# A change to a kernel

A Trainium2 kernel in raw Bass. Each change is traced through the code before it is run; then its result is given, and at the end why.

## The inputs

From the reference program:

~~~python
kernel_name = 'mk_recurrent_d2_jaxref_r8_f5a789'
~~~

The reference program's inputs, by name, type and shape:

~~~text
L0_attn_hidden_states: float32 [8, 1024, 128]
L0_attn_in_proj_w: float32 [512, 128]
L0_attn_conv_w: float32 [256, 4]
L0_attn_conv_b: float32 [256]
L0_attn_x_proj_w: float32 [96, 256]
L0_attn_dt_proj_w: float32 [256, 64]
L0_attn_dt_proj_b: float32 [256]
L0_attn_A_log: float32 [256, 16]
L0_attn_D: float32 [256]
L0_attn_out_proj_w: float32 [128, 256]
L0_ffn_expert_sel: float32 [16, 128]
L0_ffn_keys: float32 [16, 128, 32]
L0_ffn_values: float32 [16, 32, 128]
L0_ffn_route_scale: float32 [1]
L1_attn_W_left: float32 [256, 128]
L1_attn_conv_w: float32 [256, 1, 4]
L1_attn_conv_b: float32 [256]
L1_attn_W_delta: float32 [256, 256]
L1_attn_b_delta: float32 [256]
L1_attn_W_B: float32 [16, 256]
L1_attn_W_C: float32 [16, 256]
L1_attn_A_log: float32 [16]
L1_attn_W_right: float32 [256, 128]
L1_attn_ln_g: float32 [256]
L1_attn_ln_b: float32 [256]
L1_attn_W_out: float32 [128, 256]
L1_ffn_gate_w: float32 [8, 128]
L1_ffn_gate_b: float32 [8]
L1_ffn_expert_bias: float32 [8]
L1_ffn_w1: float32 [8, 128, 512]
L1_ffn_b1: float32 [8, 512]
L1_ffn_w2: float32 [8, 512, 128]
L1_ffn_b2: float32 [8, 128]
~~~

## The kernel

This version passes the check below. Parts that the changes do not touch are left out, as marked.

~~~python
from contextlib import ExitStack
import concourse.bass as bass
from concourse import mybir
ALU = mybir.AluOpType
ACT = mybir.ActivationFunctionType
AX = mybir.AxisListType
F32 = mybir.dt.float32
I32 = mybir.dt.int32
BF16 = mybir.dt.bfloat16
EXP_LN = "natural_log_exp_and_others"
P = 128
SEQS, LEN, DM = 8, 1024, 128
CH = 2
HALF = LEN // 2
TILES = LEN // P
NS = 16
UNITS = 2 * NS
TAPS = 4
RANK = 64
E0, K0, EH = 16, 4, 32
E1, FF = 8, 512
FB = FF // P
BLOCKS = LEN // P + E1 - 1
R_LAG = 3
SENTINEL = 3.0e38
EPS = 1e-5
LN_ERROR = 4e-9
LOG=[]
def at_least(eng, sem, value):
    if isinstance(value, int) and value <= 0:
        return
    eng.wait_ge(sem, value)
def build(nc, T, out):
    ctx = ExitStack()
    with ctx:
        def sb(name, shape, dt=F32):
            return ctx.enter_context(nc.sbuf_tensor(name, shape, dt))
        def pb(name):
            return ctx.enter_context(nc.psum_tensor(name, [P, 512], F32))
        def sem(name):
            return ctx.enter_context(nc.semaphore(name))
# ... lines 42 to 51 left out
        A = [sb(f"A{l}", [P, CH, NS]) for l in range(2)]
# ... lines 53 to 68 left out
        before = sb("before", [P, P], BF16)
        ones = sb("ones", [P, P], BF16)
        tile_sizes = sb("tile_sizes", [P, E1, E1])
        tile_numbers = sb("tile_numbers", [P, BLOCKS, E1])
        idle = sb("idle", [P, 2])
        small = sb("small", [P, 4, 2 * NS])
# ... lines 75 to 112 left out
        onehot = sb("onehot", [P, TILES, E1], BF16)
        marks = sb("marks", [P, BLOCKS, E1])
        ones_e = sb("ones_e", [P, E1])
        zeros = block_y[0]
        blocks_of = sb("blocks_of", [P, E1])
        block_end = sb("block_end", [P, E1])
        first_slot = sb("first_slot", [P, E1])
        place = sb("place", [P, TILES, E1])
        place_sum = sb("place_sum", [P, TILES])
        expert_f = sb("expert_f", [P, BLOCKS])
        slot_of = [sb(f"slot_of{j}", [P, TILES], I32) for j in range(2)]
        block_expert = [sb(f"block_expert{j}", [P, BLOCKS], I32) for j in range(2)]
        decay = [sb(f"decay{j}", [P, CH, HALF]) for j in range(4)]
        inject = [sb(f"inject{j}", [P, CH, HALF]) for j in range(2)]
# ... lines 127 to 139 left out
        side_ps = [pb(f"side_ps{j}") for j in range(3)]
        loaded = sem("loaded")
        prep = sem("prep")
        prep_act = sem("prep_act")
        prep_pe = sem("prep_pe")
# ... lines 145 to 150 left out
        slots_ready, experts_ready = sem("slots_ready"), sem("experts_ready")
        zeroed, scattered, gathered = sem("zeroed"), sem("scattered"), sem("gathered")
        stored = sem("stored")
        b_ready, c_ready = sem("b_ready"), sem("c_ready")
        c_copied = sem("c_copied")
# ... lines 156 to 170 left out
        gate_step0, gate_step1 = sem("gate_step0"), sem("gate_step1")
        g_ready = sem("g_ready")
        silu_ready = sem("silu_ready")
        dt_low_ready = sem("dt_low_ready")
        hi_ready, mid_ready, mid_copied = sem("hi_ready"), sem("mid_ready"), sem("mid_copied")
        lo_ready = sem("lo_ready")
        sp_act, sp_dve = sem("sp_act"), sem("sp_dve")
        u_ready, u_rest = sem("u_ready"), sem("u_rest")
        back_step1, back_done = sem("back_step1"), sem("back_done")
        back_act = sem("back_act")
        FRONT = [
            [(4, "tr0", 0), (4, "tr1", 1), (5, "x00", 0), (5, "x01", 1), (5, "logits", 2), (6, "x10", 0), (6, "x11", 1),
             (7, "z00", 0), (7, "z01", 1), (7, "z10", 2), (8, "z11", 0)]
            + [(9 + j, f"score{j}", 0) for j in range(TILES)] + [(10 + j, f"turn{j}", 1) for j in range(TILES)]
            + [(11, "values0", 2), (15, "values1", 2)],
            [(4, "tr0", 0), (4, "tr1", 1), (8, "x00", 0), (8, "x01", 1), (9, "logits", 2), (10, "x10", 0), (10, "x11", 1)] + [(12, "ranks", 0),
             (15, "z00", 0), (15, "z01", 2), (16, "z10", 0), (16, "z11", 2)],
        ]
        FRONT[0] += [(19, "proj0", 0), (19, "proj1", 1), (22, "dt00", 2), (22, "dt01", 0), (25, "dt10", 1), (25, "dt11", 2)]
        FRONT[1] += [(21, "proj0", 2), (21, "proj1", 0), (23, "dt00", 1), (23, "dt01", 0), (26, "dt10", 0), (26, "dt11", 2)]
        BACK = [
            [(8, "out0", 1), (8, "out1", 2)],
            [(5, "turned0", 2), (5, "turned1", 0), (7, "turned2", 0), (7, "turned3", 2), (11, "out0", 2), (11, "out1", 0)],
        ]
        BLOCK = []
        for i in range(BLOCKS):
            BLOCK += [(2 * i, 2, f"T{i}", 2 if 2 * i == 20 else 1), (2 * i + 1, 2, f"H{i}", 1),
                      (2 * i + 2, 2, f"Y{i}", 1 if 2 * i + 2 == 22 else 2)]
        def layer_at(seq):
            return None if seq < 0 or seq >= 2 * SEQS else int(seq >= SEQS)
        def uses(like):
            b, f = layer_at(like - 1), layer_at(like + 1)
            U = [(k, 0, n, j) for k, n, j in (BACK[b] if b is not None else [])] \
                + [(k, 1, n, j) for k, n, j in (FRONT[f] if f is not None else [])]
            U += BLOCK if layer_at(like) == 1 else []
            return [(n, j) for k, _, n, j in sorted(U, key=lambda v: (v[0], v[1], v[1] == 2 and v[2][0] == "T"))]
        BANKS = {like: [[n for n, b in uses(like) if b == j] for j in range(3)] for like in range(-1, 2 * SEQS + 1)}
        BEFORE = {like: [sum(len(BANKS[m][j]) for m in range(-1, like)) for j in range(3)] for like in BANKS}
        def use(B, name):
            g, like = B
            j = [j for j in range(3) if name in BANKS[like][j]][0]
            n = BEFORE[like][j] + BANKS[like][j].index(name) + 1
            return j, n + (0 if isinstance(g, int) else (g - like) * len(BANKS[like][j]))
        def fill(pe, B, name):
            j, count = use(B, name)
            LOG.append((B[1],name,j))
            at_least(pe, free[j], count - 1)
            return side_ps[j], full[j]
        def taken(eng, B, name):
            j, count = use(B, name)
            eng.wait_ge(free[j], count)
        def take(eng, B, name):
            j, count = use(B, name)
            eng.wait_ge(full[j], count)
            return side_ps[j], free[j]
        def wait_apart(dve, sem, value):
            dve.wait_ge(sem, value)
            dve.tensor_copy(idle[:, 1:2], idle[:, 0:1])
        block = ctx.enter_context(nc.Block())
        N_LOADS = 0
        plain = [(ident, "ident"), (part_rows, "part_rows"), (in_w, "in_w"), (conv_w[0], "conv_w0"),
                 (conv_w[1], "conv_w1"), (conv_b[0], "conv_b0"), (conv_b[1], "conv_b1"), (x_w, "x_w"),
                 (dt_w, "dt_w"), (dt_b[0], "dt_b0"), (dt_b[1], "dt_b1"), (A[0], "A_log0"), (skip_d, "skip_d"),
                 (out_w[0], "out_w0"), (out_w[1], "out_w1"), (sel_w, "sel_w"), (keys, "keys"), (values, "values"),
                 (delta_w, "delta_w"), (bc_w, "bc_w"), (ln_g, "ln_g"),
                 (ln_b, "ln_b"), (gate_w, "gate_w"), (before, "before"), (ones, "ones")]
        spreads = [(route, "route", 1), (gate_b, "gate_b", E1), (expert_bias, "expert_bias", E1)]
        N_LOADS = 16 * (len(plain) + len(spreads) + 1)
        N_LOADS += 16 * 3
        x_src = [T["x"], x1_dram]
        x_dst = [x1_dram, out]
        def rows(ap, s):
            return ap.rearrange("(s j p) d -> s p j d", s=SEQS, p=P)[bass.ds(s, 1)].rearrange("a p j d -> p (a j) d")
        LAST_BACK = 19
        def sp_load_x(sp, layer, s, g):
            at_least(sp, u_ready, g)
            sp.dma_start(x_tok[:, :, :], rows(x_src[layer], s)).then_inc(x_in, 16)
        def sp_back(sp, layer, s, g, k):
            if k == 1:
                sp.wait_ge(stored, 16 * (g + 2))
                sp.dma_start(x_back[:, :, :], rows(x_src[layer], s)).then_inc(x_back_in, 16)
            if k == (12, 19)[layer]:
                sp.wait_ge(back_done, g + 1)
                sp.dma_start(rows(x_dst[layer], s), x_back[:, :, :]).then_inc(stored, 16)
        PER_BODY = [(BLOCKS + 1) // 2, BLOCKS // 2]
        def block_count(s, i):
            return PER_BODY[i % 2] * s + i // 2 + 1
        def sp_load_block(sp, B, s, par, i):
            j = i % 2
            if i == 0:
                sp.wait_ge(scattered, 16 * TILES * (s + 1))
            sp.dma_start(block_x[j][:, :], T[f"sorted_x{par}"][i * P:(i + 1) * P, :]).then_inc(block_in[j], 16)
            e = sp.value_load(block_expert[par][0:1, i:i + 1], min_val=0, max_val=E1 - 1)
            sp.dma_start(expert[j][:, :], T["experts"][bass.ds(e, 1)].rearrange("a p n -> p (a n)"))\
                .then_inc(expert_in[j], 16)
        def sp_blocks(sp, B, s, par, k):
            i = k // 2
            if k % 2 == 0 and 1 <= i <= BLOCKS:
                taken(sp, B, f"Y{i - 1}")
                sp.dma_start(T[f"sorted_y{par}"][(i - 1) * P:i * P, :], block_y[(i - 1) % 2][:, :])\
                    .then_inc(block_out[(i - 1) % 2], 16)
            if k % 2 == 0 and i + 1 < BLOCKS:
                sp_load_block(sp, B, s, par, i + 1)
        def pe_blocks(pe, B, s, k):
            i = k // 2
            if k % 2 == 0:
                if 1 <= i <= BLOCKS:
                    n = i - 1
                    taken(pe, B, f"H{n}")
# ... lines 280 to 283 left out
                    mm.then_inc(done, 1)
                if i < BLOCKS:
                    pe.wait_ge(block_in[i % 2], 16 * block_count(s, i))
                    bank, done = fill(pe, B, f"T{i}")
                    pe.transpose(bank[:, 0:P], block_x[i % 2][:, :], ident[:, :]).then_inc(done, 1)
            elif i < BLOCKS:
                pe.wait_ge(expert_in[i % 2], 16 * block_count(s, i))
                taken(pe, B, f"T{i}")
# ... lines 292 to 296 left out
        def act_blocks(act, B, s, k):
            i = k // 2
            if i >= BLOCKS:
                return
            if k % 2 == 0:
# ... lines 302 to 311 left out
        def dve_blocks(dve, B, s, k):
            i = k // 2 - 1
            if k % 2 == 0 and 0 <= i < BLOCKS:
                at_least(dve, block_out[i % 2], 16 * (block_count(s, i) - 1))
                bank, done = take(dve, B, f"Y{i}")
                dve.tensor_tensor(block_y[i % 2][:, :], bank[:, 0:DM], expert[i % 2][:, 2 * FF + FB:2 * FF + FB + DM],
                                  ALU.add).then_inc(done, 1)
        S_SCATTER, B_GATHER = 16, 1
        def pool_waits(pool, front, back, k):
            if front is not None and k == S_SCATTER:
                s = front
                pool.wait_ge(experts_ready, s + 1)
                pool.wait_ge(zeroed, 16 * 2 * (BLOCKS - 1))
                for j in range(2):
                    at_least(pool, block_in[j], 16 * PER_BODY[j] * (s - 1))
            if back is not None and k == B_GATHER:
                for j in range(2):
                    pool.wait_ge(block_out[j], 16 * PER_BODY[j] * (back + 1))
        def pool_indirect(pool, front, back, par, k):
            if front is not None and S_SCATTER <= k < S_SCATTER + TILES // 2:
                for n in range(2):
                    j = 2 * (k - S_SCATTER) + n
                    pool.indirect_dma_start(T[f"sorted_x{par}"], bass.IndirectOffsetOnAxis(slot_of[par][:, j:j + 1], 0),
                                            xn[:, j, :], None).then_inc(scattered, 16)
            if back is not None and B_GATHER <= k < B_GATHER + TILES // 2:
                for n in range(2):
                    j = 2 * (k - B_GATHER) + n
                    pool.indirect_dma_start(g_tok[par][:, j, :], None, T[f"sorted_y{par}"],
                                            bass.IndirectOffsetOnAxis(slot_of[par][:, j:j + 1], 0)).then_inc(gathered, 16)
        S_LOAD, S_STATS, S_RSTD, S_NORM, S_TURN = 0, 1, 2, 3, 4
        S_CONV, S_X = (10, 12), ((5, 6), (8, 10))
        S_GATE = (6, 10)
        S_Z, S_SILU, S_PROJ, S_REST, S_SP, S_U = (7, 15), (18, 20), (19, 21), (21, 22), (22, 23), (29, 30)
        S_FFN = 9
        def sp_front(sp, B, layer, s, g, q, k):
            if k == S_LOAD:
                sp_load_x(sp, layer, s, g)
            if layer == 1 and k == UNITS - 1:
                sp_load_block(sp, B, s, q, 0)
        def pe_front(pe, B, layer, s, g, q, k):
            if k == S_TURN:
                pe.wait_ge(ln_step, 3 * g + 3)
                for n in range(2):
                    bank, done = fill(pe, B, f"tr{n}")
                    for j in range(4):
                        mm = pe.transpose(bank[:, j * P:(j + 1) * P], xn[:, 4 * n + j, :], ident[:, :])
                    mm.then_inc(done, 1)
            w = in_w if layer == 0 else side_w
            for c in range(CH):
                if k == S_X[layer][c]:
                    if c == 0:
                        taken(pe, B, "tr0")
                        taken(pe, B, "tr1")
                    for t in range(2):
# ... lines 366 to 374 left out
            for c in range(CH):
                for t in range(2):
                    if k == S_Z[layer] + (c + t == 2 or (layer == 1 and c == 1)):
                        bank, done = fill(pe, B, f"z{c}{t}")
                        pe.matmul(bank[:, :], w[:, (CH + c) * P:(CH + c + 1) * P], xnT[:, t * HALF:(t + 1) * HALF],
# ... lines 380 to 403 left out
            if layer == 1 and k == 12:
# ... lines 405 to 408 left out
                for j in range(TILES - 1):
                    n = TILES - 1 - j
                    pe.matmul(bank[:, (j + 1) * E1:TILES * E1], ones[:, :],
                              onehot[:, j, :].unsqueeze(1).to_broadcast([P, n, E1]), start=False, stop=(n == 1))
                for j in range(TILES):
                    mm = pe.matmul(bank[:, TILES * E1:(TILES + 1) * E1], ones[:, :], onehot[:, j, :],
                                   start=(j == 0), stop=(j == TILES - 1))
                mm.then_inc(done, 1)
            if k == S_PROJ[layer]:
                pe.wait_ge(silu_ready, g + 1)
                v, n = ((x_w, RANK + 2 * NS), (bc_w, 2 * NS))[layer]
                for t in range(2):
# ... lines 421 to 424 left out
                    mm.then_inc(done, 1)
            if k in (S_SP[layer], S_SP[layer] + 3):
                c = (k - S_SP[layer]) // 3
                if layer == 0:
                    pe.wait_ge(dt_low_ready, 2 * s + 2)
# ... lines 430 to 440 left out
        def value_read(eng, B, s, j):
            if j % 4 == 3:
                take(eng, B, f"values{j // 4}")
            else:
                eng.wait_ge(value_done, 3 * (TILES // 4) * s + 3 * (j // 4) + j % 4 + 1)
        def act_front(act, B, layer, s, g, q, k):
# ... lines 447 to 467 left out
            if layer == 0:
# ... lines 469 to 475 left out
                if 0 <= j < TILES and j % 4 == 3:
# ... lines 477 to 480 left out
                    act.activation(g_tok[q][:, j0:j0 + 4, :], bank[:, :].rearrange("p (j d) -> p j d", d=DM),
                                   ACT.Copy).then_inc(done, 1)
            if k == S_REST[layer] + 1:
                for t in range(2):
                    cols = slice(t * HALF, (t + 1) * HALF)
# ... lines 486 to 488 left out
                    act.activation(parts[q][2 * NS:4 * NS, cols], mid[q][:, cols], ACT.Copy).then_inc(mid_copied, 1)
            if k in (S_SP[layer], S_SP[layer] + 3):
                c = (k - S_SP[layer]) // 3
                n = 4 * (CH * g + c)
# ... lines 493 to 501 left out
            if k in (S_SP[layer] + 1, S_SP[layer] + 4):
# ... lines 503 to 509 left out
                act.activation(dt[q][:, c, :], sp_e[c], ACT.Copy, bias=1.0).then_inc(sp_act, 1)
            if k in (S_SP[layer] + 2, S_SP[layer] + 5):
                c = (k - S_SP[layer] - 2) // 3
                n = 4 * (CH * g + c)
                if c == 0:
# ... lines 515 to 517 left out
                if layer == 0:
                    act.activation(sp_q[c], sp_e[c], ACT.Square, scale=0.5 ** 0.5).then_inc(square_ready, 1)
            if k == S_Z[layer]:
                if layer == 0:
                    at_least(act, evac, 2 * (g - 1))
# ... lines 523 to 526 left out
                nc.scalar.preload_act_table_set(EXP_LN)
            if k == S_SILU[layer]:
                act.wait_ge(conv_step, 8 * g + 8)
                for c in range(CH):
                    i = act.activation(xl[q][:, c, :], xl[q][:, c, :], ACT.Silu, bias=conv_b[layer][:, c:c + 1])
                i.then_inc(silu_ready, 1)
                nc.scalar.preload_act_table_set(EXP_LN)
            if k == S_PROJ[layer]:
                r = RANK if layer == 0 else 0
                for t in range(2):
# ... lines 537 to 543 left out
        def dve_front(dve, B, layer, s, g, q, k):
# ... lines 545 to 561 left out
            if S_CONV[layer] <= k < S_CONV[layer] + 2 * TAPS:
# ... lines 563 to 565 left out
                if tap == 0:
                    taken(dve, B, f"x{c}0")
                    taken(dve, B, f"x{c}1")
                    if layer_at(B[1] - 1) == 1:
                        for n in range(2):
                            j, cnt = use(B, f"out{n}")
# ... lines 572 to 589 left out
            if layer == 0 and k == S_GATE[0] + 1:
# ... lines 591 to 608 left out
                dve.tensor_tensor(share[:, :, :], share[:, :, :],
                                  share_sum[:, :].unsqueeze(2).to_broadcast([P, TILES, E0]), ALU.mult).then_inc(gate_step0, 1)
            if layer == 0 and S_FFN <= k < S_FFN + TILES:
                j = k - S_FFN
# ... lines 613 to 618 left out
                dve.scalar_tensor_tensor(scored[j % 2].rearrange("p (e h) -> p e h", h=EH),
                                         bank[:, :].rearrange("p (e h) -> p e h", h=EH), 0.0,
                                         share[:, j, :].unsqueeze(2).to_broadcast([P, E0, EH]),
                                         ALU.max, ALU.mult).then_inc(done, 1)
            if layer == 1 and k == S_GATE[1]:
# ... lines 624 to 626 left out
                dve.tensor_tensor(logits, bank[:, 0:TILES * E1].rearrange("p (j e) -> p j e", e=E1),
                                  gate_b[:, :].unsqueeze(1).to_broadcast([P, TILES, E1]), ALU.add).then_inc(done, 1)
                taken(dve, B, "logits")
                dve.tensor_tensor(logits, logits,
                                  expert_bias[:, :].unsqueeze(1).to_broadcast([P, TILES, E1]), ALU.add).then_inc(gate_step1, 1)
                wait_apart(dve, gate_step1, n + 1)
                for j in range(TILES):
                    i = dve.max(top[:, j, :], probs[:, j, E1:2 * E1])
                i.then_inc(gate_step1, 1)
                dve.wait_ge(gate_step1, n + 2)
                dve.tensor_copy(wanted[:, :, 8:9], top[:, :, 0:1]).then_inc(gate_step1, 1)
            if layer == 1 and k == S_GATE[1] + 1:
                n = 5 * s
                wait_apart(dve, gate_step1, n + 3)
                for j in range(TILES):
                    i = dve.match_replace(replaced[:, j, 0:2 * E1 - 1], wanted[:, j, 8:16], probs[:, j, E1:3 * E1 - 1],
                                          -SENTINEL)
                i.then_inc(gate_step1, 1)
                dve.wait_ge(gate_step1, n + 4)
                dve.tensor_scalar(onehot[:, :, :], replaced[:, :, 0:E1], -SENTINEL, None, ALU.is_le).then_inc(gate_step1, 1)
            for c in range(CH):
                n = 3 * (CH * g + c)
                d = dt[q][:, c, :]
                if k == S_SP[layer] + 3 + 3 * c:
                    dve.wait_ge(sp_act, 4 * (CH * g + c) + 4)
                    dve.scalar_tensor_tensor(d, d, -1.0, sp_e[c], ALU.add, ALU.subtract).then_inc(sp_dve, 1)
                    dve.wait_ge(sp_dve, n + 1)
                    dve.tensor_tensor(d, sp_l[c], d, ALU.subtract).then_inc(sp_dve, 1)
                if k == S_SP[layer] + 4 + 3 * c:
                    if layer == 0:
                        dve.wait_ge(square_ready, CH * s + c + 1)
                        dve.tensor_tensor(sp_q[c], sp_e[c], sp_q[c], ALU.subtract).then_inc(series_ready, 1)
                        dve.wait_ge(series_ready, CH * s + c + 1)
                        dve.wait_ge(sp_dve, n + 2)
                        dve.scalar_tensor_tensor(d, d, -LN_ERROR, sp_q[c], ALU.add, ALU.max).then_inc(lowered, 1)
                        dve.wait_ge(lowered, CH * s + c + 1)
                    else:
                        dve.wait_ge(sp_dve, n + 2)
                    dve.scalar_tensor_tensor(d, sp_z[c], 0.0, d, ALU.max, ALU.add).then_inc(sp_dve, 1)
                    if layer == 1:
                        dve.wait_ge(sp_dve, n + 3)
                        dve.tensor_scalar(d, d, 1e-4, 10.0, ALU.max, ALU.min).then_inc(clipped, 1)
            if layer == 1 and k == 13:
                n = 4 * s
                bank, _ = take(dve, B, "ranks")
                dve.tensor_tensor(marks[:, 0:E1, :], bank[:, TILES * E1:(TILES + 1) * E1].unsqueeze(2)
                                  .to_broadcast([P, E1, E1]), tile_sizes[:, :, :], ALU.is_gt).then_inc(slot_step, 1)
                dve.wait_ge(slot_step, n + 1)
                dve.tensor_reduce(blocks_of[:, :], marks[:, 0:E1, :], AX.X, ALU.add).then_inc(slot_step, 1)
                dve.wait_ge(slot_step, n + 2)
# ... lines 677 to 680 left out
            if layer == 1 and k == 14:
                n = 4 * s
                bank, done = take(dve, B, "ranks")
                dve.wait_ge(slot_step, n + 4)
                dve.scalar_tensor_tensor(place[:, :, :], first_slot[:, :].unsqueeze(1).to_broadcast([P, TILES, E1]), float(P),
                                         bank[:, 0:TILES * E1].rearrange("p (j e) -> p j e", e=E1), ALU.mult,
                                         ALU.add).then_inc(done, 1)
# ... lines 688 to 694 left out
            if layer == 1 and k == 15:
                n = 3 * s
                dve.tensor_tensor(marks[:, :, :], block_end[:, :].unsqueeze(1).to_broadcast([P, BLOCKS, E1]),
                                  tile_numbers[:, :, :], ALU.is_le).then_inc(expert_step, 1)
                dve.wait_ge(expert_step, 2 * s + 1)
# ... lines 700 to 703 left out
                dve.tensor_scalar(block_expert[q][:, :], expert_f[:, :], float(E1 - 1), None, ALU.min)\
                    .then_inc(experts_ready, 1)
            if k == S_REST[layer]:
                r = RANK if layer == 0 else 0
                for t in range(2):
# ... lines 709 to 711 left out
                    dve.tensor_tensor(rest[t], bank[r:r + 2 * NS, :], parts[q][0:2 * NS, cols],
                                      ALU.subtract).then_inc(done, 1)
            if k == S_REST[layer] + 2:
                for t in range(2):
                    cols = slice(t * HALF, (t + 1) * HALF)
                    taken(dve, B, f"proj{t}")
                    dve.wait_ge(mid_ready, 2 * g + t + 1)
                    dve.tensor_tensor(parts[q][4 * NS:6 * NS, cols], rest[t], mid[q][:, cols],
                                      ALU.subtract).then_inc(lo_ready, 1)
            if k == S_U[layer]:
                dve.wait_ge(sp_dve, 3 * CH * (g + 1))
                if layer == 1:
# ... lines 724 to 732 left out
        def unit(g, k, lag):
            if k - lag >= UNITS:
                return g + 1, k - lag - UNITS
            return (g, k - lag) if k >= lag else (g - 1, k - lag + UNITS)
        def none(g, k):
            return isinstance(g, int) and (g < 0 or g >= 2 * SEQS)
        def count(g, k):
            return g * UNITS + (k + 1)
# ... lines 741 to 768 left out
        def act_core(act, g, k, p, like):
# ... lines 770 to 774 left out
            if not none(ga, ka) and not (like == -1 and k < UNITS - 2):
                layer = layer_at(like if ka > 1 else like + 1)
                tc, n = divmod(ka, NS)
                cols = slice(tc * HALF, (tc + 1) * HALF)
# ... lines 779 to 785 left out
        def dve_core(dve, g, k, p):
            if not none(g, k):
# ... lines 788 to 795 left out
                dve.tensor_tensor(inject[k % 2][:, :, :], u[:, :, cols],
                                  b_ps[k % 2][:, :].unsqueeze(1).to_broadcast([P, CH, HALF]), ALU.mult).then_inc(inject_ready, 1)
            gs, ks = unit(g, k, 1)
            if not none(gs, ks):
# ... lines 800 to 809 left out
        def pool_core(pool, g, k):
            if none(g, k):
                return
            tc, n = divmod(k, NS)
            pool.wait_ge(scanned, count(g, k))
            pool.wait_ge(c_copied, count(g, k))
            at_least(pool, summed, count(g, k) - 4)
            pool.tensor_tensor(weighted[k % 4][:, :, :], hs[k % 2][:, :, :],
                               c_sb[k % 2][:, :].unsqueeze(1).to_broadcast([P, CH, HALF]), ALU.mult).then_inc(weighted_ready, 1)
            if tc == 0:
                pool.tensor_copy(carry[:, n, :], hs[k % 2][:, :, HALF - 1]).then_inc(carried, 1)
        def pool_u(pool, g, p):
            pool.tensor_tensor(u[:, :, HALF:LEN], dt[p][:, :, HALF:LEN], xl[p][:, :, HALF:LEN], ALU.mult).then_inc(u_rest, 1)
        def dve_gate_y(dve, g, tc, p):
            cols = slice(tc * HALF, (tc + 1) * HALF)
            dve.wait_ge(y_taken, 2 * g + tc + 1)
            dve.tensor_tensor(xl[p][:, :, cols], xl[p][:, :, cols], zs[p][:, :, cols], ALU.mult).then_inc(evac, 1)
        def dve_take_y(dve, g, tc, p, layer):
            cols = slice(tc * HALF, (tc + 1) * HALF)
            dve.wait_ge(summed, count(g, tc * NS + NS - 1))
            if layer == 0:
                for c in range(CH):
                    i = dve.scalar_tensor_tensor(xl[p][:, c, cols], xl[p][:, c, cols], skip_d[:, c:c + 1],
                                                 y_ps[c][:, :], ALU.mult, ALU.add)
                i.then_inc(y_taken, 1)
            else:
                for c in range(CH):
                    i = dve.tensor_tensor(xl[p][:, c, cols], zs[p][:, c, cols], y_ps[c][:, :], ALU.mult)
                i.then_inc(y_taken, 1)
        def pe_back(pe, B, layer, s, g, p, k):
            if k == (8, 11)[layer]:
                if layer == 0:
                    pe.wait_ge(evac, 2 * g + 2)
                for n in range(2):
                    bank, done = fill(pe, B, f"out{n}")
                    for j in range(4):
                        cols = slice((4 * n + j) * P, (4 * n + j + 1) * P)
                        for c in range(CH):
                            mm = pe.matmul(bank[:, j * DM:(j + 1) * DM], xl[p][:, c, cols], out_w[layer][:, c, :],
                                           start=(c == 0), stop=(c == CH - 1))
                    mm.then_inc(done, 1)
            if layer == 1 and k in (5, 7):
                if k == 5:
                    pe.wait_ge(y_taken, 2 * g + 2)
                for n in (0, 1) if k == 5 else (2, 3):
                    bank, done = fill(pe, B, f"turned{n}")
                    for j in range(2):
                        for c in range(CH):
                            mm = pe.transpose(bank[:, (2 * j + c) * P:(2 * j + c + 1) * P],
                                              xl[p][:, c, (2 * n + j) * P:(2 * n + j + 1) * P], ident[:, :])
                    mm.then_inc(done, 1)
        def dve_back(dve, B, layer, s, g, p, k):
            if layer == 0 and k == (8 if layer_at(B[1] + 1) == 1 else 10):
                dve.wait_ge(g_ready, g + 1)
                for n in range(2):
                    tiles = slice(4 * n, 4 * n + 4)
                    bank, done = take(dve, B, f"out{n}")
                    dve.tensor_tensor(sum_tok[:, tiles, :], bank[:, :].rearrange("p (j d) -> p j d", d=DM),
                                      g_tok[p][:, tiles, :], ALU.mult).then_inc(done, 1)
            if layer == 1 and k in (6, 8):
                for n in (0, 1) if k == 6 else (2, 3):
                    bank, done = take(dve, B, f"turned{n}")
                    for j in range(2):
                        i = dve.bn_stats(out_stats[:, 2 * n + j, :], bank[:, 2 * j * P:2 * (j + 1) * P])
                    i.then_inc(done, 1)
            if layer == 1 and k == 8:
                for n in range(4):
                    taken(dve, B, f"turned{n}")
                dve.tensor_copy(idle[:, 1:2], idle[:, 0:1])
                for j in range(TILES):
                    i = dve.bn_aggr(out_mv[:, j, :], out_stats[:, j, :])
                i.then_inc(back_step1, 1)
                dve.wait_ge(back_step1, 4 * s + 1)
                dve.tensor_scalar(out_r[:, :], out_mv[:, :, 1], EPS, None, ALU.add).then_inc(back_step1, 1)
            if layer == 1 and k == 10:
                dve.wait_ge(back_act, 2 * s + 2)
                dve.scalar_tensor_tensor(out_nm[:, :], out_mv[:, :, 0], -1.0, out_r[:, :], ALU.mult, ALU.mult)\
                    .then_inc(back_step1, 1)
                dve.wait_ge(back_step1, 4 * s + 3)
                for j in range(TILES):
                    i = dve.scalar_tensor_tensor(sum_tok[:, j, :], gain_sum[:, :], out_nm[:, j:j + 1], bias_out[:, :],
                                                 ALU.mult, ALU.add)
                i.then_inc(back_sum, 1)
            for n in range(2 if layer == 1 and k == 12 else 0):
                if n == 0:
                    dve.wait_ge(back_sum, s + 1)
                bank, done = take(dve, B, f"out{n}")
                for j in range(4):
                    m = 4 * n + j
                    i = dve.scalar_tensor_tensor(sum_tok[:, m, :], bank[:, j * DM:(j + 1) * DM],
                                                 out_r[:, m:m + 1], sum_tok[:, m, :], ALU.mult, ALU.add)
                i.then_inc(done, 1)
            if layer == 1 and k == 17:
                taken(dve, B, "out0")
                taken(dve, B, "out1")
                dve.wait_ge(g_ready, g + 1)
                dve.tensor_tensor(sum_tok[:, :, :], sum_tok[:, :, :], g_tok[p][:, :, :], ALU.mult).then_inc(back_step1, 1)
        def pool_back(pool, B, layer, s, g, k):
            if k == (11, 18)[layer]:
                if layer == 0:
                    taken(pool, B, "out0")
                    taken(pool, B, "out1")
                else:
                    pool.wait_ge(back_step1, 4 * s + 4)
                pool.wait_ge(x_back_in, 16 * (g + 1))
                pool.tensor_tensor(x_back[:, :, :], x_back[:, :, :], sum_tok[:, :, :], ALU.add).then_inc(back_done, 1)
        def act_back(act, B, layer, s, g, p, k):
            if k == S_Z[layer]:
                if layer == 1:
                    act.wait_ge(gathered, 16 * TILES * (s + 1))
                act.activation(g_tok[p][:, :, :], g_tok[p][:, :, :], ACT.Silu).then_inc(g_ready, 1)
                if layer_at(B[1] + 1) != layer:
                    nc.scalar.preload_act_table_set(EXP_LN)
            if layer == 1 and k == 9:
                act.wait_ge(back_step1, 4 * s + 2)
                act.activation(out_r[:, :], out_r[:, :], ACT.Ln).then_inc(back_act, 1)
                act.wait_ge(back_act, 2 * s + 1)
                act.activation(out_r[:, :], out_r[:, :], ACT.Exp, scale=-0.5).then_inc(back_act, 1)
        def layer_of(g, static):
            return 0 if static < SEQS else 1
        def over_bodies(eng, body):
            body(-1, -1)
            body(0, 0)
            for layer in range(2):
                first = SEQS * layer + 1
                with eng.Fori(0, (SEQS - 2) // 2) as i:
                    for m in range(2):
                        body(first + m + 2 * i, first + m)
                body(SEQS * layer + SEQS - 1, SEQS * layer + SEQS - 1)
                if layer == 0:
                    body(SEQS, SEQS)
            body(2 * SEQS, 2 * SEQS)
        def local(g, like):
            return (0, g) if like < SEQS else (1, g - SEQS)
        @block.sync
        def _(sp):
            for dst, name in plain:
                sp.dma_start(dst[:], T[name]).then_inc(loaded, 16)
            sp.dma_start(side_w[:, :], T["side_w"]).then_inc(loaded, 16)
            for dst, name, n in ((tile_sizes, "tile_sizes", E1 * E1), (tile_numbers, "tile_numbers", BLOCKS * E1)):
                sp.dma_start(dst[:, :, :].rearrange("p a b -> p (a b)"),
                             T[name].rearrange("(a n) -> a n", a=1).to_broadcast([P, n])).then_inc(loaded, 16)
            sp.wait_ge(prep, PREP_ZERO)
            for j in range(2):
                for i in range(BLOCKS):
                    sp.dma_start(T[f"sorted_x{j}"][i * P:(i + 1) * P, :], zeros[:, :])\
                        .then_inc(zeroed if i else stored, 16)
            for dst, name, n in spreads:
                sp.dma_start(dst[:, :], T[name].rearrange("(a n) -> a n", a=1).to_broadcast([P, n])).then_inc(loaded, 16)
            sp.dma_start(A[1][:, 0, :], T["A_log1"].rearrange("(a n) -> a n", a=1).to_broadcast([P, NS])).then_inc(loaded, 16)
            def body(g, like):
                for k in range(UNITS):
                    if like >= 1:
                        layer, s = local(g - 1, like - 1)
                        sp_back(sp, layer, s, g - 1, k)
                    if like + 1 < 2 * SEQS:
                        layer, s = local(g + 1, like + 1)
                        sp_front(sp, (g, like), layer, s, g + 1, (like + 1) % 2, k)
                    if layer_at(like) == 1:
                        sp_blocks(sp, (g, like), g - SEQS, like % 2, k)
            over_bodies(sp, body)
            sp.wait_ge(stored, 16 * (2 * SEQS + 2))
        @block.tensor
        def _(pe):
            pe.wait_ge(loaded, N_LOADS)
            pe.wait_ge(prep, PREP_ONES)
            for c in range(CH):
                mm = pe.matmul(side_ps[2][:, 0:DM], one_col[:, c, :], out_w[1][:, c, :], start=(c == 0), stop=(c == CH - 1))
            mm.then_inc(prep_pe, 1)
            pe.wait_ge(prep, PREP_GAIN)
            for c in range(CH):
                mm = pe.matmul(side_ps[2][:, DM:2 * DM], one_col[:, c, :], out_w[1][:, c, :], start=(c == 0), stop=(c == CH - 1))
            mm.then_inc(prep_pe, 1)
            pe.wait_ge(prep, PREP_ALL)
            def body(g, like):
                LOG.clear() if False else None
                for k in range(UNITS):
                    pe_core(pe, g, k, like % 2)
                    if like == 2 * SEQS and k > LAST_BACK:
                        return
                    if like >= 1:
                        layer, s = local(g - 1, like - 1)
                        pe_back(pe, (g, like), layer, s, g - 1, (like - 1) % 2, k)
                    if like + 1 < 2 * SEQS:
                        layer, s = local(g + 1, like + 1)
                        pe_front(pe, (g, like), layer, s, g + 1, (like + 1) % 2, k)
                    if layer_at(like) == 1:
                        pe_blocks(pe, (g, like), g - SEQS, k)
            over_bodies(pe, body)
            for like in sorted(set(l for l,n,b in LOG)):
                for j in range(3):
                    a=[n for l,n,b in LOG if l==like and b==j]
                    if a!=BANKS[like][j]: print('DIFF',like,j,a,BANKS[like][j])
        @block.scalar
        def _(act):
            nc.scalar.preload_act_table_set(EXP_LN)
            act.wait_ge(loaded, N_LOADS)
            act.activation(A[0][:, :, :], A[0][:, :, :], ACT.Exp).then_inc(prep_act, 1)
            act.activation(small[:, 0, 0:NS], A[1][:, 0, :], ACT.Abs).then_inc(prep_act, 1)
            act.wait_ge(prep_act, 2)
            act.activation(small[:, 1, 0:NS], small[:, 0, 0:NS], ACT.Exp, scale=-1.0).then_inc(prep_act, 1)
            act.wait_ge(prep_act, 3)
            act.activation(small[:, 3, 0:NS], small[:, 1, 0:NS], ACT.Copy, bias=1.0).then_inc(prep_act, 1)
            act.wait_ge(prep_act, 4)
            act.activation(small[:, 2, 0:NS], small[:, 3, 0:NS], ACT.Ln).then_inc(prep_act, 1)
            act.wait_ge(prep, PREP_ALL)
            def body(g, like):
                for k in range(UNITS):
                    act_core(act, g, k, like % 2, like)
                    if like >= 1:
                        layer, s = local(g - 1, like - 1)
                        act_back(act, (g, like), layer, s, g - 1, (like - 1) % 2, k)
                    if like + 1 < 2 * SEQS:
                        layer, s = local(g + 1, like + 1)
                        act_front(act, (g, like), layer, s, g + 1, (like + 1) % 2, k)
                    if layer_at(like) == 1:
                        act_blocks(act, (g, like), g - SEQS, k)
            over_bodies(act, body)
        @block.vector
        def _(dve):
            step = [0]
            def link(i):
                step[0] += 1
                i.then_inc(prep, 1)
                dve.wait_ge(prep, step[0])
            link(dve.memset(zeros[:, :], 0.0))
            dve.wait_ge(loaded, N_LOADS)
            link(dve.memset(one_col[:, :, :], 0.0))
            for c in range(CH):
                link(dve.tensor_scalar(one_col[:, c, :], one_col[:, c, :], ln_b[:, c:c + 1], None, ALU.add))
            assert step[0] == PREP_ONES
            dve.wait_ge(prep_pe, 1)
            for c in range(CH):
                link(dve.tensor_scalar(out_w[1][:, c, :], out_w[1][:, c, :], ln_g[:, c:c + 1], None, ALU.mult))
            link(dve.memset(one_col[:, :, :], 1.0))
            assert step[0] == PREP_GAIN
            dve.wait_ge(prep_pe, 2)
            link(dve.tensor_copy(bias_out[:, :], side_ps[2][:, 0:DM]))
            link(dve.tensor_copy(gain_sum[:, :], side_ps[2][:, DM:2 * DM]))
            link(dve.memset(ones_e[:, :], 1.0))
            link(dve.memset(idle[:, :], 0.0))
            link(dve.memset(probs[:, :, :], SENTINEL))
            link(dve.memset(wanted[:, :, :], SENTINEL))
            link(dve.memset(conv_in[:, :, 0:TAPS - 1], 0.0))
            link(dve.tensor_copy(spread[:, :, :], part_rows[:, :].unsqueeze(2).to_broadcast([96, 2 * NS, P])))
            dve.wait_ge(prep_act, 5)
            link(dve.tensor_scalar(A[0][:, :, :], A[0][:, :, :], -1.0, None, ALU.mult))
            link(dve.scalar_tensor_tensor(small[:, 3, 0:NS], small[:, 3, 0:NS], -1.0, small[:, 1, 0:NS], ALU.add,
                                          ALU.subtract))
            link(dve.tensor_tensor(small[:, 3, 0:NS], small[:, 2, 0:NS], small[:, 3, 0:NS], ALU.subtract))
            link(dve.scalar_tensor_tensor(small[:, 3, 0:NS], A[1][:, 0, :], 0.0, small[:, 3, 0:NS], ALU.max, ALU.add))
            for c in range(CH):
                link(dve.tensor_scalar(A[1][:, c, :], small[:, 3, 0:NS], -1.0, None, ALU.mult))
            assert step[0] == PREP_ALL, step[0]
            def body(g, like):
                for k in range(UNITS):
                    dve_core(dve, g, k, like % 2)
                    if like >= 1 and k == R_LAG:
                        dve_take_y(dve, g - 1, 1, (like - 1) % 2, int(like - 1 >= SEQS))
                    if layer_at(like - 1) == 0 and k == R_LAG + 1:
                        dve_gate_y(dve, g - 1, 1, (like - 1) % 2)
                    if layer_at(like) == 0 and k == NS + R_LAG + 1:
                        dve_gate_y(dve, g, 0, like % 2)
                    if 0 <= like < 2 * SEQS and k == NS + R_LAG:
                        dve_take_y(dve, g, 0, like % 2, int(like >= SEQS))
                    if like >= 1:
                        layer, s = local(g - 1, like - 1)
                        dve_back(dve, (g, like), layer, s, g - 1, (like - 1) % 2, k)
                    if like == 2 * SEQS and k > LAST_BACK:
                        return
                    if like + 1 < 2 * SEQS:
                        layer, s = local(g + 1, like + 1)
                        dve_front(dve, (g, like), layer, s, g + 1, (like + 1) % 2, k)
                    if layer_at(like) == 1:
                        dve_blocks(dve, (g, like), g - SEQS, k)
            over_bodies(dve, body)
        @block.gpsimd
        def _(pool):
            def body(g, like):
                for k in range(UNITS):
                    front = g + 1 - SEQS if layer_at(like + 1) == 1 else None
                    back = g - 1 - SEQS if layer_at(like - 1) == 1 else None
                    pool_waits(pool, front, back, k)
                    if 0 <= like < 2 * SEQS:
                        pool_core(pool, g, k)
                    if layer_at(like - 1) is not None:
                        layer, s = local(g - 1, like - 1)
                        pool_back(pool, (g, like), layer, s, g - 1, k)
                    if 0 <= like < 2 * SEQS and k == 1:
                        pool_u(pool, g, like % 2)
                    pool_indirect(pool, front, back, (like + 1) % 2, k)
            over_bodies(pool, body)
PREP_ZERO = 1
PREP_ONES = PREP_ZERO + 1 + CH
PREP_GAIN = PREP_ONES + CH + 1
PREP_ALL = PREP_GAIN + 8 + 4 + CH
def kernel(**inputs):
# ... lines 1107 to 1111 left out
    def halves(a):
        return a.reshape((CH, P) + a.shape[1:]).swapaxes(0, 1)
    data = {
        "x": w["L0_attn_hidden_states"].reshape(SEQS * LEN, DM),
        "ident": np.eye(P, dtype=np.float32),
        "part_rows": np.tile(np.eye(2 * NS, dtype=np.float32), (3, 1)),
# ... lines 1118 to 1135 left out
        "bc_w": halves(np.concatenate([w["L1_attn_W_B"], w["L1_attn_W_C"]], axis=0).T),
        "A_log1": w["L1_attn_A_log"],
        "ln_g": halves(w["L1_attn_ln_g"]),
        "ln_b": halves(w["L1_attn_ln_b"]),
# ... lines 1140 to 1150 left out
        "tile_sizes": np.tile(np.arange(E1, dtype=np.float32) * P, E1),
# ... lines 1152 to 1154 left out
    arrays, T = {}, {}
    for name, a in data.items():
        arrays[f"in_{name}"] = np.ascontiguousarray(a)
        T[name] = nc.dram_tensor(f"in_{name}", a.shape, mybir.dt.from_np(a.dtype), kind="ExternalInput").ap()
    T["x1"] = nc.dram_tensor("x1", (SEQS * LEN, DM), F32, kind="Internal").ap()
    for j in range(2):
        T[f"sorted_x{j}"] = nc.dram_tensor(f"sorted_x{j}", (BLOCKS * P, DM), F32, kind="Internal").ap()
        T[f"sorted_y{j}"] = nc.dram_tensor(f"sorted_y{j}", (BLOCKS * P, DM), F32, kind="Internal").ap()
    out = nc.dram_tensor("out_x", (SEQS * LEN, DM), F32, kind="ExternalOutput").ap()
# ... lines 1164 to 1167 left out
~~~

## The check

Each version is built for the chip and then run in the instruction-level simulator with its race detector on. The run must end, and the outputs must be finite and agree with the reference within bounds. A version can fail by a data race, a semaphore race, a deadlock, NaN or inf, wrong values, a read of memory that it has not written, or a refusal by the build. The simulator fills memory that was never written with NaN and refuses most reads of bytes that still belong to an earlier tile. The race detector takes semaphore waits and drains, with what follows from them, as order. Queue order serves between TensorE's matmuls and transposes, except in the row-tile case below; on another engine it does not order a compute instruction's write after an earlier compute instruction's read, whatever the distance. It also counts as data races, when nothing orders them, two engines on one PSUM bank and 32-partition quadrant, reads included; two matmuls from different row tiles of one tiling mode into one bank and quadrant; and two Pool instructions in which different Q7 cores both read or both write the same 16 partitions, the cores being counted from each operand's start partition. A wait on an engine's compute instruction covers its earlier compute instructions. Most reads of SBUF or PSUM bytes last written under another tensor's name are refused, padding included.

## Change 1, to the kernel above

~~~diff
--- before.py
+++ after.py
@@ -189,7 +189,7 @@
         FRONT[0] += [(19, "proj0", 0), (19, "proj1", 1), (22, "dt00", 2), (22, "dt01", 0), (25, "dt10", 1), (25, "dt11", 2)]
         FRONT[1] += [(21, "proj0", 2), (21, "proj1", 0), (23, "dt00", 1), (23, "dt01", 0), (26, "dt10", 0), (26, "dt11", 2)]
         BACK = [
-            [(8, "out0", 1), (8, "out1", 2)],
+            [(9, "out0", 1), (9, "out1", 2)],
             [(5, "turned0", 2), (5, "turned1", 0), (7, "turned2", 0), (7, "turned3", 2), (11, "out0", 2), (11, "out1", 0)],
         ]
         BLOCK = []
@@ -341,7 +341,7 @@
         S_LOAD, S_STATS, S_RSTD, S_NORM, S_TURN = 0, 1, 2, 3, 4
         S_CONV, S_X = (10, 12), ((5, 6), (8, 10))
         S_GATE = (6, 10)
-        S_Z, S_SILU, S_PROJ, S_REST, S_SP, S_U = (7, 15), (18, 20), (19, 21), (21, 22), (22, 23), (29, 30)
+        S_Z, S_SILU, S_PROJ, S_REST, S_SP, S_U = (7, 15), (18, 20), (19, 21), (21, 22), (22, 23), (30, 30)
         S_FFN = 9
         def sp_front(sp, B, layer, s, g, q, k):
             if k == S_LOAD:
@@ -647,12 +647,12 @@
             for c in range(CH):
                 n = 3 * (CH * g + c)
                 d = dt[q][:, c, :]
-                if k == S_SP[layer] + 3 + 3 * c:
+                if k == 26 + 3 * c:
                     dve.wait_ge(sp_act, 4 * (CH * g + c) + 4)
                     dve.scalar_tensor_tensor(d, d, -1.0, sp_e[c], ALU.add, ALU.subtract).then_inc(sp_dve, 1)
                     dve.wait_ge(sp_dve, n + 1)
                     dve.tensor_tensor(d, sp_l[c], d, ALU.subtract).then_inc(sp_dve, 1)
-                if k == S_SP[layer] + 4 + 3 * c:
+                if k == 27 + 3 * c:
                     if layer == 0:
                         dve.wait_ge(square_ready, CH * s + c + 1)
                         dve.tensor_tensor(sp_q[c], sp_e[c], sp_q[c], ALU.subtract).then_inc(series_ready, 1)
@@ -837,7 +837,7 @@
                     i = dve.tensor_tensor(xl[p][:, c, cols], zs[p][:, c, cols], y_ps[c][:, :], ALU.mult)
                 i.then_inc(y_taken, 1)
         def pe_back(pe, B, layer, s, g, p, k):
-            if k == (8, 11)[layer]:
+            if k == (9, 11)[layer]:
                 if layer == 0:
                     pe.wait_ge(evac, 2 * g + 2)
                 for n in range(2):
@@ -859,7 +859,7 @@
                                               xl[p][:, c, (2 * n + j) * P:(2 * n + j + 1) * P], ident[:, :])
                     mm.then_inc(done, 1)
         def dve_back(dve, B, layer, s, g, p, k):
-            if layer == 0 and k == (8 if layer_at(B[1] + 1) == 1 else 10):
+            if layer == 0 and k == (9 if layer_at(B[1] + 1) == 1 else 10):
                 dve.wait_ge(g_ready, g + 1)
                 for n in range(2):
                     tiles = slice(4 * n, 4 * n + 4)
@@ -943,25 +943,28 @@
             return (0, g) if like < SEQS else (1, g - SEQS)
         @block.sync
         def _(sp):
-            for dst, name in plain:
+            for dst, name in plain[0::2]:
                 sp.dma_start(dst[:], T[name]).then_inc(loaded, 16)
             sp.dma_start(side_w[:, :], T["side_w"]).then_inc(loaded, 16)
             for dst, name, n in ((tile_sizes, "tile_sizes", E1 * E1), (tile_numbers, "tile_numbers", BLOCKS * E1)):
                 sp.dma_start(dst[:, :, :].rearrange("p a b -> p (a b)"),
                              T[name].rearrange("(a n) -> a n", a=1).to_broadcast([P, n])).then_inc(loaded, 16)
-            sp.wait_ge(prep, PREP_ZERO)
-            for j in range(2):
-                for i in range(BLOCKS):
-                    sp.dma_start(T[f"sorted_x{j}"][i * P:(i + 1) * P, :], zeros[:, :])\
-                        .then_inc(zeroed if i else stored, 16)
             for dst, name, n in spreads:
                 sp.dma_start(dst[:, :], T[name].rearrange("(a n) -> a n", a=1).to_broadcast([P, n])).then_inc(loaded, 16)
             sp.dma_start(A[1][:, 0, :], T["A_log1"].rearrange("(a n) -> a n", a=1).to_broadcast([P, NS])).then_inc(loaded, 16)
+            def zero_padding():
+                sp.wait_ge(prep, PREP_ZERO)
+                for j in range(2):
+                    for i in range(BLOCKS):
+                        sp.dma_start(T[f"sorted_x{j}"][i * P:(i + 1) * P, :], zeros[:, :])\
+                            .then_inc(zeroed if i else stored, 16)
             def body(g, like):
                 for k in range(UNITS):
                     if like >= 1:
                         layer, s = local(g - 1, like - 1)
                         sp_back(sp, layer, s, g - 1, k)
+                    if like == -1 and k == 1:
+                        zero_padding()
                     if like + 1 < 2 * SEQS:
                         layer, s = local(g + 1, like + 1)
                         sp_front(sp, (g, like), layer, s, g + 1, (like + 1) % 2, k)
@@ -1002,6 +1005,8 @@
                     if a!=BANKS[like][j]: print('DIFF',like,j,a,BANKS[like][j])
         @block.scalar
         def _(act):
+            for dst, name in plain[1::2]:
+                act.dma_start(dst[:], T[name]).then_inc(loaded, 16)
             nc.scalar.preload_act_table_set(EXP_LN)
             act.wait_ge(loaded, N_LOADS)
             act.activation(A[0][:, :, :], A[0][:, :, :], ACT.Exp).then_inc(prep_act, 1)
~~~

### Trace

1. The hunks in order.
   - `BACK[0]`: `out0` (bank 1) and `out1` (bank 2) are listed at unit 9 instead of 8.
   - `S_U[0]` goes from 29 to 30 (`u`, `u_ready`).
   - The two DVE softplus stages run at `26 + 3*c` and `27 + 3*c` (`dt`, `sp_e`, `sp_l`, `sp_q`, `sp_z`; `sp_dve`, `series_ready`, `lowered`, `clipped`). Layer 0 had 25/28 and 26/29.
   - `pe_back` layer 0 issues at 9.
   - `dve_back` layer 0 takes at 9 when the front is layer 1, else at 10 as before.
   - SP keeps `plain[0::2]`, and the `sorted_x` zeroing moves into body -1 at k=1.
   - ACT issues `plain[1::2]`.

2. Does the bank table still agree with PE issue order? `uses` sorts by (k, back/front/block, T last), and PE calls `pe_back`, `pe_front`, `pe_blocks` in each unit.
   - Bodies 1 to 6 (front layer 0), bank 1: tr1(4), x01(5), x11(6), z01(7), out0(9), turn0(10). Bank 2: logits(5), z10(7), out1(9), values0(11). Both sequences are as before the change.
   - Body 7, bank 1: tr1, x01(8), out0(9), x11(10). Bank 2: out1(9, back), then logits(9, front). PE issues in that order.
   - Body 8, bank 1 around there: H3(7), x01(8), T4(8), out0(9), H4(9). Bank 2: Y3(8), out1(9), logits(9), Y4(10).
   - Lengths of `BANKS[like][j]` do not change, so `BEFORE` and the loop term `(g - like) * len(...)` keep their values.

3. Can the new order deadlock in body 8?
   - `fill` of out0 waits until T4 is taken. T4's consumer is in partly hidden `act_blocks`. However, `pe_blocks` at k=9 already had `taken(pe, B, f"T{i}")` before H4, so that take cannot depend on H4 or anything later on PE. Only the layer-1 front's logits matmul and H4 now stand behind the wait.
   - `fill` of out1 waits for Y3, which DVE takes at k=8 in `dve_blocks`. DVE at k=8 no longer asks for out0/out1, so it reaches Y3 without needing PE unit 9.
   - logits waits until out1 is taken. DVE takes it at k=9 after `dve.wait_ge(g_ready, g + 1)`, which `act_back` raises at unit 7. H4 waits for out0, taken in the same DVE step.
   - DVE first asks for logits at k=10, after its out takes. No cycle appears in the printed lines.

4. In body 7, out0 now waits for x01, where earlier x01 waited for out0. Does x01's consumer need a later PE unit? In the layer-1 bodies T4 is filled in bank 1 at k=8 after x01, so PE already waited for x01's release within unit 8. That release therefore needs no PE work of unit 9. The consumer itself is in a left-out region.

5. The out matmul reads `xl[p]` one unit later, and front conv of the same parity writes `xl[q]` from `S_CONV[0]` = 10. Could conv overtake it?
   - In bodies 1 to 6, DVE at k=10 runs `dve_back` first: `take(dve, B, f"out{n}")` waits for `full` of both banks, raised on the last matmul. Conv tap 0 comes after, in `dve_front`.
   - PE matmuls complete in program order, as the Trainium skill's TensorE page states, so the last increment covers the earlier reads.
   - In bodies 7 and 8 the take is at 9 and conv starts at 12. The order holds in both cases.

6. Input to the out matmul: `pe.wait_ge(evac, 2 * g + 2)`; the second half's `dve_gate_y` runs at k = 3+1 = 4, and the first half's ran in the previous body at 20. Both precede DVE unit 9. `sum_tok` is written at DVE 9 or 10; Pool reads it at 11 after `taken(pool, B, "out0")` and `out1`. The store at SP k=12 follows `back_done`. `g_tok[p]` is ready by `g_ready`, and no layer-1 front writes `g_tok`.

7. Softplus for layer 0. The ACT stages remain at 22, 23, 24 for c=0 and 25, 26, 27 for c=1.
   - DVE c=0 runs at 26 and 27, c=1 at 29 and 30, each after `sp_act` reaches `4 * (CH * g + c) + 4`, and `square_ready`, raised at ACT 24 and 27.
   - The chain per c still gives three `sp_dve` increments in the same order: n+1, n+2, n+3.
   - At k=30 the c=1 final stage stands above `if k == S_U[layer]` in the same function, and the U block waits for `3 * CH * (g + 1)`, which is 6 for g=0. The increments are already issued, so it cannot block itself. Layer 1 had S_SP 23, hence 26/29, 27/30 and 30: exactly the same numbers as now.

8. Does something at unit 30 need `dt` earlier than DVE unit 30?
   - `act_core` prepares decay two units ahead (`layer_at(like if ka > 1 else like + 1)`), so at k=30 it handles ka=0 of the next sequence. Its waits are left out.
   - If ACT stops there for `sp_dve`, DVE at 30 needs softplus ACT work only up to 27, and its scan is at lag 1, unit 29, whose decay ACT issued about unit 27. Thus the stall resolves.

9. `u` moves to k=30. `dve_core` of unit 30 reads the second half, as `tc` is 1; Pool fills `u[:, :, HALF:LEN]` at k=1 of the next body after `pool_core`'s `scanned` wait, which is behind the U block on DVE. The exact U write is left out. The first inject using the new first half is at next k=0, after it. `sp_load_x` waits `u_ready >= g`, which just arrives a unit later.

10. Loads. `plain` has 25 entries: 13 on SP and 12 on ACT.
    - Total on `loaded`: 25 + side_w 1 + 2 tables + 3 spreads + A_log1 = 32, so 512. `N_LOADS` = 16*(25+3+1)+48 = 512.
    - Every waiter asks for the full 512, so increments from two queues cannot satisfy it early. ACT issues its DMAs before its own wait. The Trainium skill's DMA page permits plain DMAs from ACT (HWDGE), and completion is by semaphore, not queue.

11. Zeroing.
    - SP now issues the x load at k=0 of body -1 (`at_least` with 0 returns), then waits `prep >= 1`. DVE's first instruction is `memset(zeros)`, needing nothing, so the wait ends. `prep` comes from one engine in linked steps, so meeting it late is no ambiguity.
    - `stored` gets two increments (32); the first consumer is body 1, k=1, with `16 * (0 + 2)` = 32, long after the issue. Later waits add one store per sequence. `zeroed` gets 2*14*16 = 448, and Pool waits `16 * 2 * (BLOCKS - 1)` = 448.

12. Is `zeros` = `block_y[0]` overwritten too soon? DVE's first Y0 is in body 8, k=2. Its chain runs back through `block_in`, `scattered` and Pool's `zeroed` wait; the two block-0 DMAs are behind SP's `stored` wait in body 1. The scatter into `sorted_x` block 0 is ordered by the same waits, through `x_back_in`. The read of `zeros` itself follows `prep`.

13. Weighing: no printed line gives a fault. The riskiest new access is the `xl[p]` read by the out matmul at PE 9 against conv at DVE 10; the `take` of out0/out1 in `dve_back`, run before conv, closes it. The remaining doubt is in the hidden ACT waits around units 25 to 30. The forecast is a pass.

Verdict before the run: it passes the check (chance of passing: 86 in 100).

### Result

The version passed the check.

## Why change 1 passed

A near version deadlocked:

~~~text
DeadlockException: Deadlock detected!
simulate(): machine quiescent with 13 timeline(s) still parked — deadlock:
  The program has branches, so an instruction said to be still to come may never run.
  Core 0: PE is stuck at I-1320 (EventSemaphore, just before kernel.py:977): loaded (Sem100) is 448 and must be >= 512. Everything found on this core that adds to it has run; ACT I-6203 (DMACopy, kernel.py:1006) is the last in program order.
  Core 0: DVE is stuck at I-9799 (Memset, kernel.py:1039): loaded (Sem100) is 448 and must be >= 512. Everything found on this core that adds to it has run; ACT I-6203 (DMACopy, kernel.py:1006) is the last in program order.
[cut]
~~~

From that version to this one:

~~~diff
--- before.py
+++ after.py
@@ -950,4 +950,7 @@
                 sp.dma_start(dst[:, :, :].rearrange("p a b -> p (a b)"),
                              T[name].rearrange("(a n) -> a n", a=1).to_broadcast([P, n])).then_inc(loaded, 16)
+            for dst, name, n in spreads:
+                sp.dma_start(dst[:, :], T[name].rearrange("(a n) -> a n", a=1).to_broadcast([P, n])).then_inc(loaded, 16)
+            sp.dma_start(A[1][:, 0, :], T["A_log1"].rearrange("(a n) -> a n", a=1).to_broadcast([P, NS])).then_inc(loaded, 16)
             def zero_padding():
                 sp.wait_ge(prep, PREP_ZERO)
~~~

The version holds because the moved loads still add up to what every waiter asks for. `N_LOADS` is 16*(25+3+1) + 48 = 512, that is 32 DMAs of 16. After the split, SP issues 13 entries of `plain`, `side_w`, two tables, three `spreads` and `A_log1`, which is 20; ACT issues 12 through `plain[1::2]` before its own `act.wait_ge(loaded, N_LOADS)`. Together they are 32.

The easiest place to break this was the block of SP code around the zeroing, which the change lifts out of the middle of the loads. In the near version the `spreads` loop and the `A_log1` load are missing. Those are four DMAs, or 64, and the message shows exactly that: `loaded` is 448 and must be >= 512, with everything that adds to it already run. PE and DVE are both named as stuck on that wait; the rest of the message is cut.

The rule comes from the code and the message: a wait for the full sum never ends if one contributor is dropped. The zeroing itself stays safe: `zero_padding()` waits on `prep`, met by DVE's first memset, and still gives `stored` 32 and `zeroed` 448.

On a chip. No chip run of this version is shown, and a pass in the simulator leaves that open.

The trace in hindsight. The forecast was right. Step 10 decided it: it counted 32 loads against `N_LOADS`, the very sum that the near version misses by four.

The words of step 9 "which is behind the U block on DVE" hold. For `pool_u` at k=1, Pool's `scanned` wait at k=1 covers a scan that DVE issues around unit 2 of that same body, after the U block at unit 30 of the body before. 

Steps 3, 4, 8 and 9 lean on left-out ACT, PE or DVE lines; the pass settles their doubts for the simulator: the `x01` and `T4` releases, the decay waits near unit 30 and the `u` write.

To carry over. When initial loads are split across queues or a block is moved out from among them, recount every DMA that increments the shared semaphore, on all engines, against the constant that the waiters ask for.
